# A change to a kernel

A Trainium2 kernel in raw Bass. Each change is traced through the code before it is run; then its result is given, and at the end why.

## The inputs

From the reference program:

~~~python
kernel_name = 'mk_gnn_preln_d2_gnn_r8_0325d6'
~~~

The reference program's inputs, by name, type and shape:

~~~text
x: float32 [6250, 256]
src: int32 [100000]
dst: int32 [100000]
edge_type_2: int32 [100000]
edge_weight: float32 [100000]
L0_gnn_gat_W: float32 [256, 256]
L0_gnn_att_src: float32 [4, 64]
L0_gnn_att_dst: float32 [4, 64]
L0_gnn_gat_bias: float32 [256]
L0_gnn_prelu1_a: float32 [256]
L0_gnn_Wq: float32 [256, 256]
L0_gnn_bq: float32 [256]
L0_gnn_Wk: float32 [256, 256]
L0_gnn_bk: float32 [256]
L0_gnn_Wv: float32 [256, 256]
L0_gnn_bv: float32 [256]
L0_gnn_Wskip: float32 [256, 256]
L0_gnn_bskip: float32 [256]
L0_gnn_prelu2_a: float32 [256]
L1_gnn_W_src: float32 [256, 256]
L1_gnn_W_dst: float32 [256, 256]
L1_gnn_att_src: float32 [2, 8, 32]
L1_gnn_att_dst: float32 [2, 8, 32]
L1_gnn_bias: float32 [256]
L1_gnn_ln1_g: float32 [256]
L1_gnn_ln1_b: float32 [256]
L1_gnn_ln2_g: float32 [256]
L1_gnn_ln2_b: float32 [256]
L1_gnn_ffn_W1: float32 [1024, 256]
L1_gnn_ffn_b1: float32 [1024]
L1_gnn_ffn_W2: float32 [256, 1024]
L1_gnn_ffn_b2: float32 [256]
~~~

## The kernel

This version passes the check below. Parts that the changes do not touch are left out, as marked.

~~~python
import concourse.bass as bass
from concourse import mybir
from contextlib import ExitStack
F32 = mybir.dt.float32
I32 = mybir.dt.int32
BF16 = mybir.dt.bfloat16
ALU = mybir.AluOpType
ACT = mybir.ActivationFunctionType
DVE_ENGINE = mybir.EngineType.DVE
PE_ENGINE = mybir.EngineType.PE
P = 128
N = 6250
E = 100000
D = 256
NB = (N + P - 1) // P
NP = NB * P
NT = (E + P - 1) // P
PAD_NODE = NP - 1
G = 16
HALF = G // 2
VISITS = NT + NB - 1
NBATCH = (VISITS + G - 1) // G
assert NBATCH % 2 == 0
VC = (NBATCH * G + P - 1) // P
NV = VC * P
# ... lines 26 to 32 stand in the diff
H0, H2, FFN = 4, 8, 1024
W0 = D + 2 * H0
W1 = D + 4
W2 = D + 4 * H2
WA = D + 2 * H2
WQ = D + 2
EPS = 1e-5
BIGW = ARENA + NB * 3 * WQ // 2
# ... lines 41 to 65 left out
def spread(ap, n):
    return ap.unsqueeze(2).to_broadcast([ap.shape[0], ap.shape[1], n])
def constants(nc, m):
    with ExitStack() as ctx:
        S = Sems(nc, ctx, "const")
        block = ctx.enter_context(nc.Block())
        @block.gpsimd
        def _(pool):
# ... lines 74 to 77 left out
            nc.gpsimd.iota(m.ints[:, :], [[-G, HB]], base=0, channel_multiplier=1).then_inc(S["iota"], 1)
# ... lines 79 to 90 left out
def visits(nc, m, dram):
    with ExitStack() as ctx:
        S = Sems(nc, ctx, "meta")
# ... lines 94 to 102 left out
        v_end, v_idx, t_idx, blk, blk128 = (sp_.take(VC) for _ in range(5))
        tile_i = sp_.take(VC).bitcast(I32)
        before = sp_.take(NV // 2).bitcast(BF16)
# ... lines 106 to 110 left out
        ps = m.psum
# ... lines 112 to 175 left out
        def _(dve):
# ... lines 177 to 188 left out
                nc.vector.tensor_scalar(before, v_row, v_end[:, c:c + 1], None, ALU.is_gt).then_inc(S["before"], 1)
# ... lines 190 to 194 left out
            nc.vector.tensor_copy(blk128, t_idx).then_inc(S["summed"], 1)
            c_.step(nc.vector.tensor_tensor(blk, v_idx, t_idx, ALU.subtract))
            c_.step(nc.vector.tensor_scalar(blk, blk, float(NB - 1), None, ALU.min))
            dve.wait_ge(S["summed"], 1)
            c_.step(nc.vector.tensor_scalar(blk128, blk, float(P), None, ALU.mult))
            for c in range(VC):
                dve.wait_ge(S["rec"], 16 * (c + 1))
                if c:
                    dve.wait_ge(S["turned"], c)
# ... lines 204 to 225 left out
                dve.wait_ge(S["turned"], c + 1)
# ... lines 227 to 230 left out
                turned = [ps[:, i, 0:P].rearrange("p (k g) -> p k g", g=G) for i in range(5)]
# ... lines 232 to 237 left out
            first, lastd, rel0, blkr = (rows[:, a, :] for a in range(4))
# ... lines 239 to 249 left out
            c_.step(nc.vector.tensor_tensor(cont[:, 1:NV], first[:, 1:NV], lastd[:, 0:NV - 1], ALU.is_equal))
# ... lines 251 to 255 left out
            nc.vector.tensor_copy(firsts[:, 0:NBATCH], by_batch(cont)[:, 0:NBATCH, 0])
            nc.vector.tensor_copy(firsts[:, NBATCH:2 * NBATCH], by_batch(rel0)[:, 0:NBATCH, 0])
# ... lines 258 to 261 left out
class Phase:
    def __init__(self, m, name, heads, table, width, summed, keys, ring):
        self.name, self.H, self.R = name, heads, heads * G
        self.table, self.W, self.WS = table, width, summed
        self.keys = keys
# ... lines 267 to 296 stand in the diff
        return ap.rearrange("p (h g) -> p g h", h=H)
    def column(k, a):
        return m.tables[:, k % TB, a * G:(a + 1) * G]
    def rows_at(k):
        at = k * G % RING
        return X[:, at:at + G, :]
    with ExitStack() as ctx:
        S = Sems(nc, ctx, ph.name)
# ... lines 305 to 313 stand in the diff
                if k >= TB:
                    sp.wait_ge(S["distance"], (k + 1 - TB) * G)
                    sp.wait_ge(S["dotted" if ph.dot else "scaled"], (k + 1 - TB) * G)
                sp.dma_start(m.tables[:, k % TB, :], dram.tables[k, :, :]).then_inc(S[f"tables{k % TB}"], 16)
            def load_onehots(k):
                if k >= 2:
                    sp.wait_ge(S["expanded"], (k - 1) * G if ph.dot else k - 1)
                sp.dma_start(m.onehot_t[:, k % 2, :], dram.onehot_t[k, :, :]).then_inc(S[f"onehot_t{k % 2}"], 16)
            def load_positions(k):
                if k >= 2:
                    sp.wait_ge(S["onehot_t"], k - 1)
                sp.dma_start(m.rel_row.bitcast(BF16)[:, k % 2, :], dram.rel16[k * G * P:(k + 1) * G * P].rearrange("(a n) -> a n", a=1).to_broadcast([P, G * P])).then_inc(S[f"positions{k % 2}"], 16)
            def store_onehots(k):
                sp.wait_ge(S["onehot_t"], k + 1)
                sp.dma_start(dram.onehot_t[k, :, :], m.onehot_t[:, k % 2, :]).then_inc(S[f"onehot_stored{k % 2}"], 16)
            def load_segments(k):
                if k >= 2:
                    sp.wait_ge(S["maxes"], k - 1)
                for h in range(H):
# ... lines 333 to 350 stand in the diff
        @block.gpsimd
        def _(pool):
            for v in range(VISIT_END):
                k, g = divmod(v, G)
                if g == 0:
                    pool.wait_ge(S[f"tables{k % TB}"], (k // TB + 1) * 16)
                if v >= RING:
                    pool.wait_ge(S["summed"], v - RING + 1)
                pool.indirect_dma_start(X[:, v % RING, :], None, ph.table,
                                        bass.IndirectOffsetOnAxis(ap=column(k, 0)[:, g:g + 1].bitcast(I32), axis=0)).then_inc(S[f"rows{v // QUARTER % groups}"], 16)
# ... lines 361 to 378 stand in the diff
                    act.wait_ge(S[f"tables{k % TB}"], (k // TB + 1) * 16)
                if v >= 4:
                    act.wait_ge(S["onehot"], v - 3)
                nc.scalar.activation(m.dist[:, v % 4, :], m.iota[:, :], ACT.Abs, scale=-1.0,
                                     bias=column(k, 1)[:, g:g + 1]).then_inc(S["distance"], 1)
# ... lines 384 to 405 stand in the diff
            def block_of(v, n):
                return nc.values_load_multi_w_load_instructions(
                    m.blocks[0:1, v:v + n], engines=[PE_ENGINE], min_val=0, max_val=NB - 1,
                    skip_runtime_bounds_check_because="visits() keeps them within the blocks")[1]
            def expand(v, blk):
                k, g = divmod(v, G)
                if g == 0:
                    if ph.name == "gat":
                        pe.wait_ge(S["onehot_t"], k + 1)
                    else:
# ... lines 416 to 481 stand in the diff
                if k >= 2:
                    dve.wait_ge(S["expanded"], k - 1)
                    dve.wait_ge(S[f"onehot_stored{k % 2}"], k // 2 * 16)
                nc.vector.tensor_scalar(m.onehot_t[:, k % 2, :], m.rel_row.bitcast(BF16)[:, k % 2, :],
                                        m.pcol[:, 0:1], None, ALU.is_equal).then_inc(S["onehot_t"], 1)
            def dot(v):
                dve.wait_ge(S["expanded"], v + 1)
                landed(dve, v)
                if v >= 2:
# ... lines 491 to 497 stand in the diff
                dve.wait_ge(S["expanded"], k + 1)
# ... lines 499 to 520 stand in the diff
                add_part(k, 2, "with_middle", "taken")
            def type_zero(k):
                dve.wait_ge(S["taken"], k + 1)
                nc.vector.tensor_copy(by_visit(raw), m.both[:, :, 0:H]).then_inc(S["type_zero"], 1)
            def type_one(k):
                dve.wait_ge(S["type_zero"], k + 1)
                nc.vector.copy_predicated(by_visit(raw), column(k, 4).bitcast(I32).unsqueeze(2).to_broadcast([P, G, H]), m.both[:, :, H:2 * H]).then_inc(S["type_one"], 1)
            def leaky(k):
                dve.wait_ge(S["type_one" if ph.typed else "taken"], k + 1)
                nc.vector.scalar_tensor_tensor(raw, raw, 0.2, raw, ALU.mult, ALU.max).then_inc(S["leaky"], 1)
# ... lines 531 to 541 stand in the diff
                if k:
                    dve.wait_ge(S["joined"], k)
                nc.vector.tensor_tensor_scan(ahead, seg_bias(k)[:, 0:P], logit_ps, m.joined_t[0:R, (k + 1) % 2, 64:65], ALU.add, ALU.max).then_inc(S["ahead"], 1)
            def scan_back(k):
                dve.wait_ge(S["ahead"], k + 1)
                nc.vector.tensor_tensor_scan(local[:, ::-1], seg_bias(k)[:, 1:P + 1][:, ::-1], ahead[:, ::-1], -BIG, ALU.add, ALU.max).then_inc(S["local"], 1)
            def ends(k):
                dve.wait_ge(S["local"], k + 1)
                nc.vector.tensor_copy(m.ends[0:R, 0:64].rearrange("p (a n) -> p a n", a=2)[:, :, 0:1],
                                      local[:, 0:P:P - 1].unsqueeze(2)).then_inc(S["ends"], 1)
            def turn_ends(k):
                dve.wait_ge(S["ends"], k + 1)
                nc.vector.transpose(m.ends_t[0:RQ, :], m.ends[0:RQ, :]).then_inc(S["ends_turned"], 1)
            def run_scans(k):
# ... lines 556 to 559 left out
            def from_others(k):
# ... lines 561 to 563 left out
            def join(k):
# ... lines 565 to 567 left out
            def carry(k):
                dve.wait_ge(S["inner"], k + 1)
                nc.vector.tensor_copy(m.joined[0:RQ, 64:96].rearrange("p (h g) -> p h g", h=2),
                                      m.joined[0:RQ, 32:64].rearrange("p (h g) -> p h g", h=2)[:, :, G - 1:G].to_broadcast([RQ, 2, G])).then_inc(S["carry"], 1)
            def turn_joined(k):
                dve.wait_ge(S["carry"], k + 1)
                nc.vector.transpose(m.joined_t[0:RQ, k % 2, :], m.joined[0:RQ, :]).then_inc(S["joined"], 1)
            def join_first(k):
                dve.wait_ge(S["joined"], k + 1)
                nc.vector.scalar_tensor_tensor(with_first, first_b(k), m.joined_t[0:R, k % 2, 0:1], local, ALU.add, ALU.max).then_inc(S["with_first"], 1)
                nc.vector.tensor_tensor(m.grown[0:R, :], m.joined_t[0:R, (k + 1) % 2, 64:65], m.joined_t[0:R, k % 2, 0:1], ALU.subtract).then_inc(S["shrunk"], 1)
            def join_last(k):
                dve.wait_ge(S["with_first"], k + 1)
                nc.vector.scalar_tensor_tensor(seg_max, last_b(k), m.joined_t[0:R, k % 2, 32:33], with_first, ALU.add, ALU.max).then_inc(S["maxes"], 1)
                dve.wait_ge(S["shrunk"], k + 1)
                nc.vector.tensor_scalar(m.growth[0:R, 0:H], m.first_row[0:R, 0:H], m.grown[0:R, 0:1], m.cont[0:R, k:k + 1], ALU.mult, ALU.mult).then_inc(S["growth"], 1)
            def shift(k):
# ... lines 585 to 591 stand in the diff
                dve.wait_ge(S["weights"], k + 1)
                nc.vector.tensor_tensor(m.edge_scale[:, :, 0:H], rows_at(k)[:, :, D:D + H], spread(column(k, 5), H), ALU.mult).then_inc(S["edge_scale"], 1)
            def scale_rows(v):
                k, g = divmod(v, G)
                if g == 0:
                    if ph.typed:
                        dve.wait_ge(S["edge_scale"], k + 1)
                    else:
                        dve.wait_ge(S["weights"], k + 1)
                row = X[:, v % RING, 0:D].rearrange("p (h c) -> p h c", h=H)
                w = m.edge_scale[:, g, 0:H] if ph.typed else X[:, v % RING, D:D + H]
                nc.vector.tensor_tensor(row, row, spread(w, D // H), ALU.mult).then_inc(S["scaled"], 1)
            def rescale(k, blk):
                dve.wait_ge(S["shrink"], k + 1)
                if k:
                    dve.wait_ge(S["added"], k * G)
                if ph.dot:
                    row = m.acc[:, bass.ds(blk * WA, ph.WS)]
                    nc.vector.tensor_scalar(row, row, m.shrink[:, 0:1], None, ALU.mult).then_inc(S["rescaled"], 1)
                    return
                row = m.acc[:, bass.ds(blk * WA, D)].rearrange("p (h c) -> p h c", h=H)
                den = m.acc[:, bass.ds(blk * WA + D, H)]
                nc.vector.tensor_tensor(row, row, spread(m.shrink[:, 0:H], D // H), ALU.mult)
                nc.vector.tensor_tensor(den, den, m.shrink[:, 0:H], ALU.mult).then_inc(S["rescaled"], 1)
            def add(v, blk):
                dve.wait_ge(S["summed"], v + 1)
                if v % G == 0:
                    dve.wait_ge(S["rescaled"], v // G + 1)
                else:
                    dve.wait_ge(S["added"], v)
# ... lines 622 to 659 stand in the diff
    def take(self, *shape):
        n = 1
        for s in shape:
            n *= s
        ap = self.tensor[:, self.at:self.at + n]
        self.at += n
        assert self.at <= self.tensor.shape[1], self.at
        if len(shape) == 2:
            ap = ap.rearrange("p (a b) -> p a b", a=shape[0])
        if len(shape) == 3:
            ap = ap.rearrange("p (a b c) -> p a b c", a=shape[0], b=shape[1])
        return ap
U = 4
def node_blocks(eng, *stages):
    last = max(lag for lag, _ in stages)
# ... lines 675 to 693 left out
def all_landed(eng, S, name):
    for p in range(U):
        eng.wait_ge(S[f"{name}{p}"], 16 * ((NB - p + U - 1) // U))
def use(eng, sem, b, ahead=0):
    if isinstance(b, int):
        if b - ahead >= 0:
            eng.wait_ge(sem, b - ahead + 1)
    else:
        eng.wait_ge(sem, b + (1 - ahead))
# ... lines 703 to 706 left out
def head_mask_into(nc, m, chain, mask, C, heads):
    shift = {64: 6, 32: 5}[C]
# ... lines 709 to 716 left out
def prepare_gat(nc, m, args, sp_):
    w = sp_.take(2, W0)
    raw = sp_.take(2, D)
    turned = sp_.take(2, D)
    att = sp_.take(2, 2)
    mask = sp_.take(2, H0)
    att_m = sp_.take(2, 2 * H0)
    ps = m.psum
    with ExitStack() as ctx:
        S = Sems(nc, ctx, "pgat")
        block = ctx.enter_context(nc.Block())
        @block.sync
        def _(sp):
            sp.dma_start(raw, args.gat_W.rearrange("(c p) n -> p c n", p=P)).then_inc(S["load"], 16)
# ... lines 731 to 734 left out
        def _(pool):
            nc.gpsimd.iota(m.head_int[:, 0:2 * H0], [[P, 2], [-64, H0]], base=0, channel_multiplier=1).then_inc(S["iota"], 1)
# ... lines 737 to 762 left out
            nc.vector.tensor_copy(w[:, :, D:W0], ps[:, 2, 0:16].rearrange("p (k j) -> p k j", k=2)).then_inc(S["done"], 1)
    return w
def layernorm_stats(nc, dve, S, x, st, b, idle, tag="ln"):
# ... lines 766 to 770 left out
def inverse_root(nc, pool, S, m, st, b, tag="ln"):
    use(pool, S[tag + "_var"], b)
    nc.gpsimd.tensor_tensor(st[:, 9:10], st[:, 8:9], m.half[:, :], ALU.pow).then_inc(S[tag + "_rstd"], 1)
def nodes_in(nc, m, args, dram, w, sp_):
    x, h, hT, row, st, rest = sp_.take(U, D), sp_.take(U, D), sp_.take(2, D), sp_.take(U, W0), sp_.take(U, 10), sp_.take(NB, H0)
    tab = m.tab_of(H0)
    ps = m.psum
    with ExitStack() as ctx:
        S = Sems(nc, ctx, "in")
# ... lines 780 to 843 left out
def head_factors(nc, m, dram, H, src_at, dst_at, eps, sp_, name):
    keep, own = sp_.take(NB, H), sp_.take(NB, H)
    at = sp_.at
    t = [sp_.take(NB, H) for _ in range(5)]
    sp_.at = at
# ... lines 849 to 852 left out
        S = Sems(nc, ctx, name)
# ... lines 854 to 867 left out
            nc.vector.tensor_tensor(t[1], t[1], t[2], ALU.subtract).then_inc(S["shifted"], 1)
            dve.wait_ge(S["shifted"], 1)
            nc.vector.tensor_tensor(t[2], t[0], t[2], ALU.subtract).then_inc(S["shifted"], 1)
# ... lines 871 to 878 left out
def prepare_attn(nc, m, args, sp_):
    w, wskip = sp_.take(2, WQ), sp_.take(2, D)
    qrow, gat_b, slope, skip_b = sp_.take(WQ), sp_.take(D), sp_.take(D), sp_.take(D)
    at = sp_.at
    wq, wk, wq_t, wk_t = sp_.take(2, D), sp_.take(2, D), sp_.take(2, D), sp_.take(2, WQ)
    bq, bqs = sp_.take(2), sp_.take(2, P)
    ps = m.psum
    with ExitStack() as ctx:
        S = Sems(nc, ctx, "pattn")
# ... lines 888 to 922 left out
            nc.vector.tensor_scalar(qrow, ps[:, 6, 0:WQ], float(D) ** -0.5, None, ALU.mult).then_inc(S["done"], 1)
    sp_.at = at
# ... lines 925 to 929 left out
def nodes_mid(nc, m, dram, weights, keep, own, sp_):
    w, wskip, qrow, gat_b, slope, skip_b = weights
    h, t1, x1, skip = sp_.take(U, D), sp_.take(U, D), sp_.take(U, W1), sp_.take(U, D)
    t2, low, xT, q, rest = sp_.take(2, D), sp_.take(2, D), sp_.take(2, D), sp_.take(2, WQ), sp_.take(2, WQ)
    tab = m.tab_of(WQ)
    ps = m.psum
    with ExitStack() as ctx:
        S = Sems(nc, ctx, "mid")
# ... lines 938 to 951 left out
                nc.gpsimd.tensor_tensor(by_heads(t2[:, p % 2, :], H0), by_heads(h[:, p, :], H0), spread(one(own[:, bass.ds(b, 1), :]), D // H0), ALU.mult).then_inc(S["own"], 1)
# ... lines 953 to 956 left out
        def _(act):
            def turned(b, p):
# ... lines 959 to 992 left out
        def _(dve):
            def output(b, p):
                use(dve, S["x1"], b, U)
                nc.vector.tensor_tensor(by_heads(t1[:, p, :], H0), by_heads(acc_rows(m, b, 0, D), H0), spread(one(keep[:, bass.ds(b, 1), :]), D // H0), ALU.mult).then_inc(S["kept"], 1)
# ... lines 997 to 1017 left out
            def low_part(b, p):
# ... lines 1019 to 1023 left out
def prepare_typed(nc, m, args, dram, sp_):
# ... lines 1025 to 1027 left out
    at = sp_.at
    ws, wd = sp_.take(2, D), sp_.take(2, D)
    att, mask, att_m = sp_.take(2, 4), sp_.take(2, H2), sp_.take(2, 4 * H2)
    acc = m.acc[:, :].rearrange("p (b w) -> p b w", b=NB)
    ps = m.psum
    with ExitStack() as ctx:
        S = Sems(nc, ctx, "ptyped")
# ... lines 1035 to 1077 left out
            nc.vector.tensor_copy(w[:, :, D:W2], ps[:, 2:4, 0:4 * H2]).then_inc(S["done"], 1)
    sp_.at = at
    return w, wv, bv, slope, per_den, share
def nodes_between(nc, m, args, dram, weights, sp_):
# ... lines 1082 to 1086 left out
    tab = m.tab_of(2 * H2)
    ps = m.psum
    with ExitStack() as ctx:
        S = Sems(nc, ctx, "between")
# ... lines 1091 to 1108 left out
        def _(act):
# ... lines 1110 to 1120 left out
            def turned(b, p):
# ... lines 1122 to 1207 left out
    ps = m.psum
    FC = FFN // P
    with ExitStack() as ctx:
        S = Sems(nc, ctx, "pffn")
# ... lines 1212 to 1232 left out
            nc.vector.tensor_copy(w2_t.rearrange("p (a f) n -> p a (f n)", a=4), ps[:, 4:8, :]).then_inc(S["done"], 1)
    return w1_t, w2_t, b1, rows
def nodes_ffn(nc, m, args, dram, weights, keep, own, sp_):
# ... lines 1236 to 1239 left out
    t1, t2, z, uT, v = (more.take(2, D) for _ in range(5))
    g = more.take(2, FC, P)
    st, st2 = sp_.take(U, 10), sp_.take(U, 10)
    ps = m.psum
    with ExitStack() as ctx:
        S = Sems(nc, ctx, "ffn")
# ... lines 1246 to 1262 left out
                nc.gpsimd.tensor_tensor(by_heads(t2[:, p % 2, :], H2), by_heads(xs[:, p, :], H2), spread(one(own[:, bass.ds(b, 1), :]), D // H2), ALU.mult).then_inc(S["own"], 1)
# ... lines 1264 to 1282 left out
        def _(act):
            def turned(b, p):
# ... lines 1285 to 1322 left out
        def _(dve):
            idle = dve.alloc_register("ffn_idle")
            def attention(b, p):
                use(dve, S["z"], b, 2)
                nc.vector.tensor_tensor(by_heads(t1[:, p % 2, :], H2), by_heads(acc_rows(m, b, 0, D), H2), spread(one(keep[:, bass.ds(b, 1), :]), D // H2), ALU.mult).then_inc(S["kept"], 1)
# ... lines 1328 to 1330 left out
                nc.vector.tensor_tensor(z[:, p % 2, :], t1[:, p % 2, :], t2[:, p % 2, :], ALU.add).then_inc(S["z"], 1)
                use(dve, S["z"], b)
                layernorm_stats(nc, dve, S, z[:, p % 2, :], st[:, p, :], b, idle, "l1")
            def normalize(b, p):
                use(dve, S["l1_rstd"], b)
                nc.vector.tensor_scalar(z[:, p % 2, :], z[:, p % 2, :], st[:, p, 6:7], st[:, p, 9:10], ALU.subtract, ALU.mult).then_inc(S["zn"], 1)
# ... lines 1337 to 1350 left out
            def output(b, p):
                use(dve, S["l2_rstd"], b)
                vacated(dve, S[f"out_stored{p}"], b, p)
                nc.vector.tensor_scalar(o[:, p, :], v[:, p % 2, :], st2[:, p, 6:7], st2[:, p, 9:10], ALU.subtract, ALU.mult).then_inc(S["vn"], 1)
# ... lines 1355 to 1357 left out
def build_program(nc, x, edges, weights, gat_W, att_src0, att_dst0, gat_bias, prelu1, Wq, bq, Wk, bk, Wv, bv, Wskip, bskip, prelu2,
# ... lines 1359 to 1363 left out
    (args.ln1_g, args.ln1_b, args.ln2_g, args.ln2_b, args.W1, args.b1, args.W2, args.b2, args.out) = (ln1_g, ln1_b, ln2_g, ln2_b, ffn1, b1, ffn2, b2, out)
    m, dram = Held(), Held()
    dram.edges, dram.weights = edges, weights
    with ExitStack() as ctx:
        def sb(name, shape, dt=F32):
            return ctx.enter_context(nc.sbuf_tensor(name, shape, dt))
        def dr(name, shape, dt=F32):
            return nc.dram_tensor(name, shape, dt, kind="Internal").ap()
        dram.rel16 = dr("visit_positions", [NV * P], BF16)
        dram.onehot_t = dr("onehots", [NBATCH, P, G * P], BF16)
        dram.scal = dr("visit_scalars", [4, NV])
        dram.tables = dr("edge_tables", [NV // G, P, A * G])
        dram.segs = dr("visit_segments", [NV, SEG])
        dram.joins = dr("visit_joins", [NV // G, 4, 2, G])
        dram.firsts = dr("batch_firsts", [2, NBATCH])
        dram.t0 = dr("table_gat", [NP, W0])
        dram.t1 = dr("table_attn", [NP, W1])
        dram.t2 = dr("table_typed", [NP, W2])
        dram.skip = dr("skip_rows", [NP, D])
        dram.x2 = dr("x_after_layer0", [NP, D])
        dram.h1 = dr("h_layer1", [NP, D])
        m.big = sb("big", [P, BIGW])
# ... lines 1386 to 1392 stand in the diff
        def tab_of(keys):
            whole = m.big[:, ARENA:BIGW] if keys == WQ else small_tab
            return whole.bitcast(BF16)[:, 0:NB * 3 * keys].rearrange("p (b s k) -> p b s k", b=NB, s=3)
        m.tab_of = tab_of
        m.iota, m.pcol, m.ident = sb("iota", [P, P]), sb("pcol", [P, 1]), sb("ident", [P, P])
        m.half, m.ones = sb("half", [P, 1]), sb("ones", [P, P])
        m.ints, m.head_int = sb("ints", [P, HB], I32), sb("head_int", [P, 2 * HB], I32)
        m.first_row = sb("first_row", [P, HB])
# ... lines 1401 to 1408 stand in the diff
        m.joined, m.joined_t = sb("joined", [P, 96]), sb("joined_t", [P, 2, 96])
        m.grown, m.growth, m.shrink = sb("grown", [P, 1]), sb("growth", [P, HB]), sb("shrink", [P, HB])
        m.both, m.edge_scale = sb("both", [P, G, 2 * HB]), sb("edge_scale", [P, G, HB])
        m.weight, m.neg_weight = sb("weight", [P, 2, G]), sb("neg_weight", [P, 2, G])
        m.junk = sb("junk", [P, 2, WQ])
        m.psum = ctx.enter_context(nc.psum_tensor("psum", [P, 8, 512], F32))
        constants(nc, m)
        visits(nc, m, dram)
# ... lines 1417 to 1432 stand in the diff
        nodes_ffn(nc, m, args, dram, w, keep, own, space)
_INS = ["x", "edges", "weights", "L0_gnn_gat_W", "L0_gnn_att_src", "L0_gnn_att_dst", "L0_gnn_gat_bias", "L0_gnn_prelu1_a",
        "L0_gnn_Wq", "L0_gnn_bq", "L0_gnn_Wk", "L0_gnn_bk", "L0_gnn_Wv", "L0_gnn_bv", "L0_gnn_Wskip", "L0_gnn_bskip",
        "L0_gnn_prelu2_a", "L1_gnn_W_src", "L1_gnn_W_dst", "L1_gnn_att_src", "L1_gnn_att_dst", "L1_gnn_bias", "L1_gnn_ln1_g",
        "L1_gnn_ln1_b", "L1_gnn_ln2_g", "L1_gnn_ln2_b", "L1_gnn_ffn_W1", "L1_gnn_ffn_b1", "L1_gnn_ffn_W2", "L1_gnn_ffn_b2"]
# ... lines 1438 to 1448 left out
    given["weights"] = tiled(given["edge_weight"], 0)
# ... lines 1450 to 1460 left out
~~~

## The check

Each version is built for the chip and then run in the instruction-level simulator with its race detector on. The run must end, and the outputs must be finite and agree with the reference within bounds. A version can fail by a data race, a semaphore race, a deadlock, NaN or inf, wrong values, a read of memory that it has not written, or a refusal by the build. The simulator fills memory that was never written with NaN and refuses most reads of bytes that still belong to an earlier tile.

## Change 1, to the kernel above

~~~diff
--- before.py
+++ after.py
@@ -26,7 +26,7 @@
 HB = 8
 A = 6
 SEG = 3 * P + 1
-ARENA = 10400
+ARENA = 11440
 BIG = 1e30
 DST_SCALE = 1e30
 FAR = 1000.0
@@ -267,30 +267,46 @@
         self.dot = name == "attn"
         self.typed = name == "typed"
         self.ring = ring
-        self.masked_at = {"gat": 2, "attn": 4, "typed": 3}[name]
+        self.masked_at = 15 + G - DOT_AHEAD if self.dot else -7
+        self.sum_banks = {"gat": 6, "attn": 4, "typed": 5}[name]
+        self.add_after = 2 if self.typed else 3
         self.X = m.big[:, 0:ring * width].rearrange("p (v w) -> p v w", w=width)
         self.tab = m.tab_of(keys)
-DOT_AHEAD = 28
+DOT_AHEAD = 34
+SCALE_AHEAD = 3
 VISIT_END = NBATCH * G
-LEAD = 2 * G
+FIRST_SLOT = -4 * G
 QUARTER = 4
-TB = 5
+TB = 6
+OB = 8
+def batch_at(slot, offset):
+    k, left = divmod(slot - offset, G)
+    return k + 1 if left == 0 and 0 <= k + 1 < NBATCH else None
 def edge_pass(nc, m, dram, ph):
     H, R, X, K, RING = ph.H, ph.R, ph.X, ph.keys, ph.ring
     RQ = max(R, 32)
     ps = m.psum
     groups = RING // QUARTER
-    SB = 3 if ph.dot else 4
-    exp_banks = (3, 4, 5)
+    SB = ph.sum_banks
     per_bank = G if not ph.typed else G // 2
+    spread_bank = SB
+    logit_at = 0 if ph.dot else per_bank * 3 * K
+    logit_ps = ps[0:R, 7 if ph.dot else 6, logit_at:logit_at + P]
+    max_at = P if ph.dot else 0
+    max_ps = ps[:, 7, max_at:max_at + R]
+    grow_ps = ps[:, 7, max_at + R:max_at + R + H]
+    shifted, raw = m.shifted[:, 0:R], m.raw[:, 0:R]
+    def logit(k):
+        return m.logit[:, k % 2, 0:R]
     def sum_ps(v):
         return ps[:, v % SB, 0:ph.WS]
-    def expanded_at(g):
-        return ps[:, 4 + g // per_bank, (g % per_bank) * 3 * K:(g % per_bank + 1) * 3 * K]
-    logit_ps = ps[0:R, 6, 0:P]
-    max_ps = ps[:, 6, P:P + R]
-    grow_ps = ps[:, 7, 0:H]
-    logit, shifted, raw = m.logit[:, 0:R], m.shifted[:, 0:R], m.raw[:, 0:R]
+    def dot_ps(v):
+        return ps[:, SB + v % 3, 0:K]
+    def spread_ps(g):
+        return ps[:, spread_bank + g // per_bank, (g % per_bank) * 3 * K:(g % per_bank + 1) * 3 * K]
+    def spread_part(s):
+        banks = ps[:, spread_bank:spread_bank + G // per_bank, 0:per_bank * 3 * K]
+        return banks.rearrange("p a (g s k) -> p a g s k", s=3, k=K)[:, :, :, s, :]
     def by_head(ap):
         return ap.rearrange("p (h g) -> p h g", h=H)
     def by_visit(ap):
@@ -305,9 +321,6 @@
         block = ctx.enter_context(nc.Block())
         def landed(eng, v):
             eng.wait_ge(S[f"rows{v // QUARTER % groups}"], (v // RING + 1) * QUARTER * 16)
-        def batch_at(v):
-            k, g = (v + G) // G, v % G
-            return k if 0 <= k < NBATCH else None, g
         @block.sync
         def _(sp):
             def load_tables(k):
@@ -333,18 +346,18 @@
                     sp.dma_start(m.seg[h * G:(h + 1) * G, k % 2, :], dram.segs[k * G:(k + 1) * G, :]).then_inc(S[f"segments{k % 2}"], 16)
                 for q in range(RQ // 32):
                     sp.dma_start(m.joins[32 * q:32 * q + 1, k % 2, :], dram.joins[k:k + 1, :, :, :].rearrange("k a t g -> k (a t g)")).then_inc(S[f"joins{k % 2}"], 16)
-            load_tables(0)
-            load_tables(1)
+            for k in range(3):
+                load_tables(k)
             for k in range(NBATCH):
                 if ph.name == "gat":
                     load_positions(k)
                 else:
                     load_onehots(k)
                 load_segments(k)
-                if k + 2 < NBATCH:
-                    load_tables(k + 2)
                 if ph.name == "gat":
                     store_onehots(k)
+                if k + 3 < NBATCH:
+                    load_tables(k + 3)
             if ph.name == "gat":
                 sp.wait_ge(S["onehot_stored0"], NBATCH // 2 * 16)
                 sp.wait_ge(S["onehot_stored1"], NBATCH // 2 * 16)
@@ -361,18 +374,19 @@
         @block.scalar
         def _(act):
             def weigh(k):
+                act.wait_ge(S["shifted"], k + 1)
+                if ph.dot:
+                    nc.scalar.activation(m.weight[:, k % 2, 0:G], shifted, ACT.Exp).then_inc(S["weights"], 1)
+                else:
+                    nc.scalar.activation(rows_at(k)[:, :, D:D + H], by_visit(shifted), ACT.Exp).then_inc(S["weights"], 1)
                 act.wait_ge(S["grown"], k + 1)
                 if k:
                     act.wait_ge(S["rescaled"], k)
                 nc.scalar.activation(m.shrink[:, 0:H], grow_ps, ACT.Exp, scale=m.first_hot[:, k:k + 1]).then_inc(S["shrink"], 1)
-                act.wait_ge(S["shifted"], k + 1)
                 if ph.dot:
-                    nc.scalar.activation(m.weight[:, k % 2, 0:G], shifted, ACT.Exp).then_inc(S["weights"], 1)
                     act.wait_ge(S["weights"], k + 1)
                     nc.scalar.activation(m.neg_weight[:, k % 2, 0:G], m.weight[:, k % 2, 0:G], ACT.Copy, scale=-1.0).then_inc(S["neg"], 1)
                     act.wait_ge(S["neg"], k + 1)
-                else:
-                    nc.scalar.activation(rows_at(k)[:, :, D:D + H], by_visit(shifted), ACT.Exp).then_inc(S["weights"], 1)
             def distance(v):
                 k, g = divmod(v, G)
                 if g == 0:
@@ -384,22 +398,22 @@
             def onehot(v):
                 k, g = divmod(v, G)
                 act.wait_ge(S["distance"], v + 1)
-                if v >= 4:
-                    act.wait_ge(S["summed"], v - 3)
+                if v >= OB:
+                    act.wait_ge(S["summed"], v + 1 - OB)
                 if ph.dot:
-                    nc.scalar.activation(m.onehot[:, v % 4, :], m.dist[:, v % 4, :], ACT.Relu,
+                    nc.scalar.activation(m.onehot[:, v % OB, :], m.dist[:, v % 4, :], ACT.Relu,
                                          scale=m.neg_weight[:, k % 2, g:g + 1], bias=m.weight[:, k % 2, g:g + 1]).then_inc(S["onehot"], 1)
                 else:
-                    nc.scalar.activation(m.onehot[:, v % 4, :], m.dist[:, v % 4, :], ACT.Relu,
+                    nc.scalar.activation(m.onehot[:, v % OB, :], m.dist[:, v % 4, :], ACT.Relu,
                                          scale=-1.0, bias=m.ones[:, 0:1]).then_inc(S["onehot"], 1)
-            weigh_at = G - 1 if ph.dot else G - 2
-            for v in range(-LEAD, VISIT_END):
-                if 0 <= v + 3 < VISIT_END and v + 3 >= 0:
+            weigh_at = G - 1 if ph.dot else ph.masked_at + 20
+            for v in range(FIRST_SLOT, VISIT_END):
+                if 0 <= v + 3 < VISIT_END:
                     distance(v + 3)
                 if v >= 0:
                     onehot(v)
-                k, g = batch_at(v)
-                if k is not None and g == weigh_at:
+                k = batch_at(v, weigh_at)
+                if k is not None:
                     weigh(k)
         @block.tensor
         def _(pe):
@@ -416,66 +430,67 @@
                         pe.wait_ge(S[f"onehot_t{k % 2}"], (k // 2 + 1) * 16)
                     if not ph.dot and k:
                         pe.wait_ge(S["taken"], k)
+                        pe.wait_ge(S["ahead"], k)
                 onehot_t = m.onehot_t[:, k % 2, g * P:(g + 1) * P]
                 if ph.dot:
                     if v >= 3:
                         pe.wait_ge(S["dotted"], v - 2)
                     for s in range(3):
-                        last = nc.tensor.matmul(ps[:, exp_banks[v % 3], 0:K], onehot_t, ph.tab[:, bass.ds(blk, 1), s, :].rearrange("p a k -> p (a k)"),
+                        last = nc.tensor.matmul(dot_ps(v), onehot_t, ph.tab[:, bass.ds(blk, 1), s, :].rearrange("p a k -> p (a k)"),
                                                 start=(s == 0), stop=(s == 2))
                     last.then_inc(S["expanded"], 1)
                     return
-                last = nc.tensor.matmul(expanded_at(g), onehot_t, ph.tab[:, bass.ds(blk, 1), :, :].rearrange("p a s k -> p (a s k)"), start=True, stop=True)
+                last = nc.tensor.matmul(spread_ps(g), onehot_t, ph.tab[:, bass.ds(blk, 1), :, :].rearrange("p a s k -> p (a s k)"), start=True, stop=True)
                 if g == G - 1:
                     last.then_inc(S["expanded"], 1)
             def turn_logits(k):
                 pe.wait_ge(S["logits"], k + 1)
-                nc.tensor.transpose(logit_ps, logit, m.ident[:, :]).then_inc(S["turned"], 1)
+                if ph.dot and k:
+                    pe.wait_ge(S["shrink"], k)
+                nc.tensor.transpose(logit_ps, logit(k), m.ident[:, :]).then_inc(S["turned"], 1)
             def turn_max(k):
                 pe.wait_ge(S["maxes"], k + 1)
+                if k:
+                    pe.wait_ge(S["shrink"], k)
                 nc.tensor.transpose(max_ps, m.seg_max[0:R, :], m.ident[0:R, 0:R]).then_inc(S["max_turned"], 1)
                 pe.wait_ge(S["growth"], k + 1)
-                if k:
-                    pe.wait_ge(S["shrink"], k)
                 nc.tensor.matmul(grow_ps, m.ones[0:R, :], m.growth[0:R, 0:H], start=True, stop=True).then_inc(S["grown"], 1)
-            blks = ()
-            for v in range(-2 * LEAD, VISIT_END):
+            for v in range(FIRST_SLOT, VISIT_END):
                 if ph.dot:
-                    u = v + DOT_AHEAD + 1
+                    u = v + DOT_AHEAD + 2
                     if 0 <= u < VISIT_END:
                         if u % 4 == 0:
                             blks = block_of(u, 4)
                         expand(u, blks[u % 4])
-                else:
-                    k, g = (v + 2 * G) // G, v % G
-                    if 0 <= k < NBATCH and 4 <= g < 12:
-                        u = k * G + 2 * (g - 4)
-                        if g % 2 == 0:
-                            blks = block_of(u, 4)
-                        for i in range(2):
-                            expand(u + i, blks[(u + i) % 4])
                 if v >= 0:
                     pe.wait_ge(S["onehot"], v + 1)
                     if not ph.dot:
                         pe.wait_ge(S["scaled"], v + 1)
                     if v >= SB:
                         pe.wait_ge(S["added"], v + 1 - SB)
-                    nc.tensor.matmul(sum_ps(v), m.onehot[:, v % 4, :], X[:, v % RING, 0:ph.WS], start=True, stop=True).then_inc(S["summed"], 1)
-                k, g = batch_at(v)
+                    nc.tensor.matmul(sum_ps(v), m.onehot[:, v % OB, :], X[:, v % RING, 0:ph.WS], start=True, stop=True).then_inc(S["summed"], 1)
+                if not ph.dot:
+                    for i in range(4):
+                        k = batch_at(v, i - 14)
+                        if k is not None:
+                            blks = block_of(k * G + 4 * i, 4)
+                            for j in range(4):
+                                expand(k * G + 4 * i + j, blks[j])
+                k = batch_at(v, ph.masked_at + 2)
                 if k is not None:
-                    if g == ph.masked_at + 2:
-                        turn_logits(k)
-                    if g == ph.masked_at + 9:
-                        turn_max(k)
+                    turn_logits(k)
+                k = batch_at(v, ph.masked_at + (12 if ph.dot else 13))
+                if k is not None:
+                    turn_max(k)
         @block.vector
         def _(dve):
             seg_bias, first_b, last_b = (lambda k: m.seg[0:R, k % 2, 0:P + 1]), (lambda k: m.seg[0:R, k % 2, P + 1:2 * P + 1]), (lambda k: m.seg[0:R, k % 2, 2 * P + 1:SEG])
             ahead, local, with_first, seg_max = m.ahead[0:R, :], m.local[0:R, :], m.with_first[0:R, :], m.seg_max[0:R, :]
             def joins(k):
                 return m.joins[0:RQ, k % 2, :].rearrange("p (a n) -> p a n", a=4)
-            def blocks_of(k):
+            def block_of(v, n):
                 return nc.values_load_multi_w_load_instructions(
-                    m.blocks[0:1, k * G:(k + 1) * G], engines=[DVE_ENGINE], min_val=0, max_val=NB - 1,
+                    m.blocks[0:1, v:v + n], engines=[DVE_ENGINE], min_val=0, max_val=NB - 1,
                     skip_runtime_bounds_check_because="visits() keeps them within the blocks")[1]
             def transposed_onehot(k):
                 dve.wait_ge(S[f"positions{k % 2}"], (k // 2 + 1) * 16)
@@ -491,7 +506,7 @@
                     dve.wait_ge(S["dotted"], v - 1)
                 if v % G == 0 and v:
                     dve.wait_ge(S["logits"], v // G)
-                nc.vector.tensor_tensor_reduce(out=m.junk[:, v % 2, 0:K], in0=ps[:, exp_banks[v % 3], 0:K], in1=X[:, v % RING, 0:K], scale=1.0,
+                nc.vector.tensor_tensor_reduce(out=m.junk[:, v % 2, 0:K], in0=dot_ps(v), in1=X[:, v % RING, 0:K], scale=1.0,
                                                scalar=0.0, op0=ALU.mult, op1=ALU.add,
                                                accum_out=m.raw[:, v % G:v % G + 1]).then_inc(S["dotted"], 1)
             def source_logits(k):
@@ -499,22 +514,17 @@
                 for q in range(0, G, QUARTER):
                     landed(dve, k * G + q)
                 if ph.typed:
-                    parts = ps[:, 4:6, 0:8 * 3 * K].rearrange("p a (g s k) -> p a g s k", s=3, k=K)
-                    both = m.both.rearrange("p (a g) k -> p a g k", a=2)
                     own = rows_at(k).rearrange("p (a g) w -> p a g w", a=2)[:, :, :, D:D + 2 * H]
-                    nc.vector.tensor_tensor(both, own, parts[:, :, :, 0, :], ALU.add).then_inc(S["with_high"], 1)
-                    return
-                parts = ps[:, 4, 0:G * 3 * K].rearrange("p (g s k) -> p g s k", s=3, k=K)
-                nc.vector.tensor_tensor(by_visit(raw), rows_at(k)[:, :, D:D + H], parts[:, :, 0, :], ALU.add).then_inc(S["with_high"], 1)
+                    nc.vector.tensor_tensor(m.both.rearrange("p (a g) k -> p a g k", a=2), own, spread_part(0), ALU.add).then_inc(S["with_high"], 1)
+                else:
+                    nc.vector.tensor_tensor(by_visit(raw), rows_at(k)[:, :, D:D + H], spread_part(0)[:, 0], ALU.add).then_inc(S["with_high"], 1)
             def add_part(k, s, after, done):
                 dve.wait_ge(S[after], k + 1)
                 if ph.typed:
-                    parts = ps[:, 4:6, 0:8 * 3 * K].rearrange("p a (g s k) -> p a g s k", s=3, k=K)
                     both = m.both.rearrange("p (a g) k -> p a g k", a=2)
-                    nc.vector.tensor_tensor(both, both, parts[:, :, :, s, :], ALU.add).then_inc(S[done], 1)
-                    return
-                parts = ps[:, 4, 0:G * 3 * K].rearrange("p (g s k) -> p g s k", s=3, k=K)
-                nc.vector.tensor_tensor(by_visit(raw), by_visit(raw), parts[:, :, s, :], ALU.add).then_inc(S[done], 1)
+                    nc.vector.tensor_tensor(both, both, spread_part(s), ALU.add).then_inc(S[done], 1)
+                else:
+                    nc.vector.tensor_tensor(by_visit(raw), by_visit(raw), spread_part(s)[:, 0], ALU.add).then_inc(S[done], 1)
             def middle_part(k):
                 add_part(k, 1, "with_high", "with_middle")
             def low_part(k):
@@ -531,11 +541,11 @@
             def masked(k):
                 if ph.dot:
                     dve.wait_ge(S["dotted"], (k + 1) * G)
-                    nc.vector.tensor_tensor(logit, raw, column(k, 2), ALU.add).then_inc(S["logits"], 1)
+                    nc.vector.tensor_tensor(logit(k), raw, column(k, 2), ALU.add).then_inc(S["logits"], 1)
                 else:
                     dve.wait_ge(S["leaky"], k + 1)
                     mask = column(k, 2).unsqueeze(1).to_broadcast([P, H, G])
-                    nc.vector.tensor_tensor(by_head(logit), by_head(raw), mask, ALU.add).then_inc(S["logits"], 1)
+                    nc.vector.tensor_tensor(by_head(logit(k)), by_head(raw), mask, ALU.add).then_inc(S["logits"], 1)
             def scan_ahead(k):
                 dve.wait_ge(S["turned"], k + 1)
                 dve.wait_ge(S[f"segments{k % 2}"], (k // 2 + 1) * 16 * H)
@@ -585,7 +595,7 @@
                 dve.wait_ge(S["max_turned"], k + 1)
                 if not ph.dot:
                     nc.vector.tensor_tensor(rows_at(k)[:, :, D + H:D + 2 * H], by_visit(max_ps), spread(column(k, 3), H), ALU.mult)
-                nc.vector.tensor_tensor(shifted, logit, max_ps, ALU.subtract).then_inc(S["shifted"], 1)
+                nc.vector.tensor_tensor(shifted, logit(k), max_ps, ALU.subtract).then_inc(S["shifted"], 1)
             def edge_scale(k):
                 if not ph.typed:
                     return
@@ -622,38 +632,45 @@
                 row = m.acc[:, bass.ds(blk * WA, ph.WS)]
                 nc.vector.tensor_tensor(row, row, sum_ps(v), ALU.add).then_inc(S["added"], 1)
             c = ph.masked_at
-            summing = {"gat": [(0, 0, source_logits), (0, 1, middle_part), (1, 0, low_part), (1, 1, leaky), (c, 0, masked)],
-                       "attn": [(c - 1, 1, masked)],
-                       "typed": [(0, 0, source_logits), (0, 1, middle_part), (1, 0, low_part), (1, 1, type_zero), (2, 0, type_one), (2, 1, leaky), (c, 0, masked)]}[ph.name]
-            parts = summing + [
-                (c + 3, 0, scan_ahead), (c + 3, 1, scan_back), (c + 4, 0, ends), (c + 4, 1, turn_ends), (c + 5, 0, run_scans), (c + 5, 1, from_others),
-                (c + 6, 0, join), (c + 6, 1, carry), (c + 7, 0, turn_joined), (c + 7, 1, join_first), (c + 8, 0, join_last),
-                (c + 10, 0, shift)]
+            summing = {"gat": [(c - 2, 0, source_logits), (c - 2, 1, middle_part), (c - 1, 0, low_part), (c - 1, 1, leaky), (c, 0, masked)],
+                       "attn": [(c, 1, masked)],
+                       "typed": [(c - 3, 0, source_logits), (c - 3, 1, middle_part), (c - 2, 0, low_part), (c - 2, 1, type_zero), (c - 1, 0, type_one), (c - 1, 1, leaky), (c, 0, masked)]}[ph.name]
+            joining = [(c + 6, 0, scan_ahead), (c + 6, 1, scan_back), (c + 7, 0, ends), (c + 7, 1, turn_ends)]
+            if ph.dot:
+                joining += [(c + 8, 0, run_scans), (c + 8, 0, from_others), (c + 8, 1, join), (c + 8, 1, carry),
+                            (c + 9, 0, turn_joined), (c + 9, 1, join_first), (c + 10, 0, join_last), (c + 16, 0, shift)]
+            else:
+                joining += [(c + 8, 0, run_scans), (c + 8, 1, from_others), (c + 9, 0, join), (c + 9, 1, carry),
+                            (c + 10, 0, turn_joined), (c + 10, 1, join_first), (c + 11, 0, join_last), (c + 17, 0, shift)]
+            ones = [(-18, 1, transposed_onehot)] if ph.name == "gat" else []
+            parts = ones + summing + joining
             nc.vector.memset(m.acc[:, :], 0.0).then_inc(S["cleared"], 1)
             nc.vector.memset(m.joined_t[:, 1, 64:65], -BIG).then_inc(S["cleared"], 1)
             dve.wait_ge(S["cleared"], 2)
-            blks, first = (), ()
-            for v in range(-3 * G, VISIT_END + 1):
-                if not ph.dot and 0 <= v + 2 < VISIT_END:
-                    if (v + 2) % G == 0:
-                        edge_scale((v + 2) // G)
-                    scale_rows(v + 2)
-                if ph.dot and 0 <= v + DOT_AHEAD < VISIT_END:
-                    dot(v + DOT_AHEAD)
-                if ph.name == "gat" and v % G == 2 and 0 <= v // G + 2 < NBATCH:
-                    transposed_onehot(v // G + 2)
-                k, g = batch_at(v)
+            L = ph.add_after
+            for v in range(FIRST_SLOT, VISIT_END + L):
+                if ph.dot:
+                    if 0 <= v + DOT_AHEAD < VISIT_END:
+                        dot(v + DOT_AHEAD)
+                elif 0 <= v + SCALE_AHEAD < VISIT_END:
+                    if (v + SCALE_AHEAD) % G == 0:
+                        edge_scale((v + SCALE_AHEAD) // G)
+                    scale_rows(v + SCALE_AHEAD)
                 for at, place, part in parts:
-                    if k is not None and (at, place) == (g, 0):
+                    k = batch_at(v, at)
+                    if place == 0 and k is not None:
                         part(k)
-                if v >= 1:
-                    add(v - 1, blks[(v - 1) % G])
+                u = v - L
+                if u >= 0:
+                    if u % 4 == 0:
+                        blks = block_of(u, 4)
+                    if u % G == 0:
+                        rescale(u // G, blks[0])
+                    add(u, blks[u % 4])
                 for at, place, part in parts:
-                    if k is not None and (at, place) == (g, 1):
+                    k = batch_at(v, at)
+                    if place == 1 and k is not None:
                         part(k)
-                if v >= 0 and v % G == 0 and v < VISIT_END:
-                    blks = blocks_of(v // G)
-                    rescale(v // G, blks[0])
 class Space:
     def __init__(self, tensor, at=0):
         self.tensor, self.at = tensor, at
@@ -1386,7 +1403,7 @@
         m.arena = m.big[:, 0:ARENA]
         m.acc = sb("acc", [P, NB * WA])
         m.blocks = sb("blocks", [1, NV], I32)
-        kept = Space(m.big[:, :], 16384)
+        kept = Space(m.big[:, :], 64 * W2)
         small_tab = kept.take(NB * 3 * H2)
         m.rel_row = kept.take(2, G * P // 2)
         m.self_logit = kept.take(NB, 4 * H2)
@@ -1401,8 +1418,8 @@
         m.first_hot, m.cont = sb("first_hot", [P, NBATCH]), sb("cont", [P, NBATCH])
         m.tables, m.seg, m.joins = sb("tables", [P, TB, A * G]), sb("seg", [P, 2, SEG]), sb("joins", [P, 2, 4 * 2 * G])
         m.onehot_t = sb("onehot_t", [P, 2, G * P], BF16)
-        m.onehot, m.dist = sb("onehot", [P, 4, P]), sb("dist", [P, 4, P])
-        m.raw, m.logit, m.shifted = sb("raw", [P, P]), sb("logit", [P, P]), sb("shifted", [P, P])
+        m.onehot, m.dist = sb("onehot", [P, OB, P]), sb("dist", [P, 4, P])
+        m.raw, m.logit, m.shifted = sb("raw", [P, P]), sb("logit", [P, 2, P]), sb("shifted", [P, P])
         m.ahead, m.local, m.with_first, m.seg_max = sb("ahead", [P, P]), sb("local", [P, P]), sb("with_first", [P, P]), sb("seg_max", [P, P])
         m.ends, m.ends_t = sb("ends", [P, 64]), sb("ends_t", [P, 64])
         m.runs, m.outer = sb("runs", [P, 68]), sb("outer", [P, 64])
@@ -1417,16 +1434,16 @@
         space = Space(m.arena)
         w = prepare_gat(nc, m, args, space)
         nodes_in(nc, m, args, dram, w, space)
-        edge_pass(nc, m, dram, Phase(m, "gat", H0, dram.t0, W0, W0, H0, 48))
+        edge_pass(nc, m, dram, Phase(m, "gat", H0, dram.t0, W0, W0, H0, 64))
         space = Space(m.arena)
         keep, own = head_factors(nc, m, dram, H0, 0, H0, 1e-16, space, "fgat")
         w = prepare_attn(nc, m, args, space)
         nodes_mid(nc, m, dram, w, keep, own, space)
-        edge_pass(nc, m, dram, Phase(m, "attn", 1, dram.t1, W1, WQ, WQ, 40))
+        edge_pass(nc, m, dram, Phase(m, "attn", 1, dram.t1, W1, WQ, WQ, 44))
         space = Space(m.arena)
         w = prepare_typed(nc, m, args, dram, space)
         nodes_between(nc, m, args, dram, w, space)
-        edge_pass(nc, m, dram, Phase(m, "typed", H2, dram.t2, W2, WA, 2 * H2, 48))
+        edge_pass(nc, m, dram, Phase(m, "typed", H2, dram.t2, W2, WA, 2 * H2, 64))
         space = Space(m.arena)
         keep, own = head_factors(nc, m, dram, H2, 0, 2 * H2, 0.0, space, "ftyped")
         w = prepare_ffn(nc, m, args, space)
~~~

### Trace

1. Inventory, in diff order.
   - ARENA goes 10400→11440.
   - The Phase offsets, sum_banks, DOT_AHEAD 34, TB 6 and OB 8 are new. So is `batch_at`.
   - The PSUM map is redrawn, and logit gets two buffers.
   - SP preloads three tables, and `load_tables(k + 3)` comes after the store.
   - ACT `weigh` is reordered. The onehot ring becomes 8.
   - PE expansions move, `turn_logits` gets a new wait, `turn_max` waits for shrink before its transpose, and `max_ps` and `grow_ps` now sit in bank 7.
   - The DVE schedule moves: rescale and add lag by 2 or 3, and `block_of` loads four.
   - `kept` starts at 64*W2, and the rings become 64, 44 and 64.

2. SBUF total in bytes.
   - NB=49, so BIGW=11440+49*3*258/2=30403 words, 121612 B. acc is 53312. NBATCH=52 and NV=896, so blocks is 3584. Sum 178508.
   - Small constants 1672, first_hot and cont 416, tables 2304, seg 3080, joins 1024, onehot_t 8192. Sum 195196.
   - onehot 4096, dist 2048, raw/logit/shifted 2048, scan rows 2048, ends 512, runs/outer 528. Sum 206476.
   - joined 1152, grown/growth/shrink 68, both/edge_scale 1536, weights 256, junk 2064. Sum 211552.
   - The Trainium skill's SBUF page gives about 208 KiB usable. It fits with about 1,200 B left.

3. Does any ring overrun its region? gat 64*264=16896. typed 64*288=18432, exactly the start of `kept`. attn 44*260=11440, exactly ARENA, where its table starts. `kept` ends at 18432+1176+2048+1568=23224, under 30403. The space `more` is set up on omitted lines. Nothing printed overlaps.

4. Timing rule: `batch_at(slot, offset)` places batch k at slot 16(k-1)+offset. For gat this gives expand(k) at 16k-30..-27, source_logits 16k-25, masked 16k-23, turn_logits 16k-21, scan_ahead 16k-17, join_last 16k-12, turn_max 16k-10, shift 16k-6, weigh 16k-3. For k=0 the earliest slot is -34, after FIRST_SLOT -64. For k=51 all are below 832.

5. Deadlock in gat? expand(k) waits `S["ahead"], k`, given at 16k-33. scale_rows(16k) at DVE slot 16k-3 waits weights, whose shifted comes at 16k-6. `add` at slot u+3 waits PE slot u. PE at v waits `added` v-5, met at DVE slot v-3. ACT onehot(v) waits summed v-7. Every dependency points backwards.

6. Deadlock in attn? Offset c=-3. expand(u) runs at PE slot u-36 and dot(v) at DVE slot v-34. Its landed group reaches v+3, whose gather waits summed index v-41, seven slots earlier. turn_logits at 16k-17 waits shrink of batch k-1, issued by ACT at 16k-17 after onehot(16k-17), which needs only older sums. SP's `load_tables(k + 3)` waits for distance of batch k-3, ACT slot 16k-36, before PE needs onehots k+1 at 16k-20. No cycle appears.

7. Table and row reuse. Batches 3, 4 and 5 fill unused table slots. Batch 6 waits distance and scaled (or dotted) ≥16. In attn masked(0) reads column 2 after dotted, but distance 15 needs onehot(11), hence weights of batch 0, hence logits. In gat, gather v waits summed v-63. Each rows semaphore gets the next round only after a sum that needed landed rows. Both close.

8. PSUM map. gat: sums 0-5, spread 0..192 and logits 192..320 in bank 6, max 0..64 and grow 64..68 in bank 7. typed: sums 0-4, spread in 5 and 6, logits 384..512 of bank 6, max 0..128 and grow 128..136 of bank 7. attn: sums 0-3, dots 4-6, and logit, max and grow all in bank 7. All columns fit 512.

9. Bank 6 in gat: expand(k) waits taken and ahead of k-1. turn_logits waits logits, which follows the last read of the spread. No reader is open during a write.

10. Bank 7: ACT reads `grow_ps` after `act.wait_ge(S["shifted"], k + 1)`, so it follows DVE's read of `max_ps`. The next turn_max waits shrink k. Those pairs are ordered.

11. Is the remaining pair ordered: the grow matmul against DVE's `max_ps` read? PE issues `transpose(max_ps, ...).then_inc(S["max_turned"], 1)`, waits only `S["growth"], k + 1`, then writes `grow_ps`. DVE's shift waits only `S["max_turned"], k + 1`, then reads `max_ps`. growth comes from join_last, before shift. Neither side waits for the other: no wait on grown in shift, none on shifted in PE. In the old map max was in bank 6 and grow in bank 7.

12. Could another DVE wait imply the matmul is done? For gat k=1, turn_max is at PE slot 6, after the sum of visit 6. Shift is at DVE slot 10, place 0, before add(7). The last add is add(6), at slot 9, satisfied by the sum that precedes turn_max. For k=0 (slots -10 and -6) there are no adds. source_logits(1) at -9 waits expanded 2, issued at PE slots -14..-11, also earlier. transposed_onehot and scale_rows give nothing later. The gap stays open for gat.

13. Same question elsewhere. attn: dot(16k+31) at slot 16k-3 waits an expansion from PE slot 16k-5, after turn_max at 16k-7, so it is ordered until dots run out. At k=51 it is open. typed: lag 2 lets add(16k-9) order later batches, but k=0 has no add. So the ordering elsewhere is incidental.

14. The bytes differ, but both accesses use all 128 partitions of bank 7. The Trainium skill's PSUM page says a TensorE write and a VectorE read in one bank and quadrant collide even at disjoint columns, and tells authors to guard by bank. In practice DVE's slots may delay shift past the short matmul, so whether the values suffer is uncertain. Order alone does not exclude it.

15. Other reuse: `logit(k)` alternates and is overwritten only by masked(k+2), after shift(k). shrink is guarded by rescaled. The dist ring of 4 is guarded by onehot. onehot slots are guarded by summed.

16. Weighing: space, rings, tables and deadlock close by arithmetic. The one open point is bank 7, where the grow matmul and shift's read have no ordering in the first gat batch. A detector that treats banks as the conflict unit should report it first; one that needs overlap in time might not. The forecast is a PSUM bank conflict.

Verdict before the run: it fails with a data race (chance of passing: 36 in 100).

### Result

The version failed with a data race.

~~~text
PsumBankConflict: PSUM bank conflict (core 0): DVE READ(psum) and the earlier PE WRITE(psum) both use PSUM bank 7, partitions 0-31, and nothing orders them: the earlier instruction is PE instruction #323 and engine DVE is only synchronized with PE instructions through #322.
Prior Instruction I-10281 :  PE Matmult wait:S[gat_growth]>=1 out=[dt.float32@psum_set+3648:[[4096, 128], [1, 4]]] in=[dt.float32@growth_set:[[8, 64], [1, 4]], dt.float32@ones_set:[[128, 64], [1, 128]]] start_tensor_calc=True stop_tensor_calc=True tile_size=(64, 128) tile_position=(0, 0)  update:S[gat_grown]++1
Current Instruction I-23177 : DVE TensorTensor wait:S[gat_max_turned]>=1 out=[dt.float32@big_set+260:[[30403, 128], [264, 16], [1, 4]]] in=[dt.float32@psum_set+3584:[[4096, 128], [1, 16], [16, 4]], dt.float32@tables_set+48:[[576, 128], [1, 16], [0, 4]]] op=AluOpType.mult 
~~~

## Trying a fix

Step 11 found it. PE #323 is the `gat_grown` matmul; DVE, having waited only `gat_max_turned`, is synchronized through #322, the transpose, when its mult reads bank 7. A repair needs a `grown` wait before `shift`'s first read, covering all three phases and keeping the bank layout.

~~~diff
--- before.py
+++ after.py
@@ -594,4 +594,5 @@
             def shift(k):
                 dve.wait_ge(S["max_turned"], k + 1)
+                dve.wait_ge(S["grown"], k + 1)
                 if not ph.dot:
                     nc.vector.tensor_tensor(rows_at(k)[:, :, D + H:D + 2 * H], by_visit(max_ps), spread(column(k, 3), H), ALU.mult)
~~~

The wait puts both of shift's reads of `max_ps` after the matmul into `grow_ps`. It closes no cycle: that matmul needs only growth from the earlier join_last and shrink of the preceding batch. The next grown increment follows shrink k, hence shifted k and this wait, so the count is safe too. The remaining risk is a fault in the later attn or typed pass, or in left-out lines, that the first stop hid. Chance of passing: 85 in 100.

The patched version failed with a data race.

~~~text
RaceCondition: Single-core race (core 0)
WRITE(edge_scale) without proper synchronization with prior op READ(edge_scale) which is DVE instruction #7792, but this WRITE is only synchronized with DVE instructions through #7791.
Prior Instruction I-109346 : DVE TensorTensor out=[dt.float32@big_set+4320:[[30403, 128], [1, 256]]] in=[dt.float32@big_set+4320:[[30403, 128], [1, 256]], dt.float32@edge_scale_set+120:[[128, 128], [1, 8], [0, 32]]] op=AluOpType.mult  update:S[typed_scaled]++1
Current Instruction I-109357 : DVE TensorTensor wait:S[typed_weights]>=2 out=[dt.float32@edge_scale_set:[[128, 128], [1, 128]]] in=[dt.float32@big_set+4864:[[30403, 128], [288, 16], [1, 8]], dt.float32@tables_set+176:[[576, 128], [1, 16], [0, 8]]] op=AluOpType.mult  update:S[typed_edge_scale]++1
~~~

### A second try, on top of the first

The bank 7 fault is gone; gat and attn completed, and typed now shows another that it hid. The prior op's offsets are 4320 = 15*288 and 120 = 15*8, so `scale_rows(15)`, DVE #7792, reads `edge_scale`; `edge_scale(1)`, waiting `typed_weights>=2`, overwrites it while DVE is synchronized through #7791. Weights cover DVE only through `shift(1)`. In the new order shift is at slot 10, `scale_rows(15)` at 12 and `edge_scale(1)` at 13; formerly shift stood at 13, after `scale_rows(15)`. Moving shift to `c + 17` with SCALE_AHEAD 3 set it off. Same-engine order does not suffice here. A repair must wait for all `k * G` scalings before the overwrite; waiting in `edge_scale` keeps the new schedule.

~~~diff
--- before.py
+++ after.py
@@ -602,4 +602,6 @@
                     return
                 dve.wait_ge(S["weights"], k + 1)
+                if k:
+                    dve.wait_ge(S["scaled"], k * G)
                 nc.vector.tensor_tensor(m.edge_scale[:, :, 0:H], rows_at(k)[:, :, D:D + H], spread(column(k, 5), H), ALU.mult).then_inc(S["edge_scale"], 1)
             def scale_rows(v):
~~~

Before `edge_scale(k)`, exactly k*G scalings have been issued on DVE, so the wait is met by earlier instructions and cannot deadlock; the next increment follows it in the same stream. The other typed reuses close: `both` and `raw` through taken and ahead into expanded, `logit` through weights. What remains is the rest of the typed pass and the left-out lines after it, which the run has not reached. Chance of passing: 86 in 100.

The patched version passed the check.

The run confirms both waits together; the first wait alone carried the run past the bank report into the typed pass, the second was not run alone, and the patched version was not run on a chip. They cure both faults as the check reports them; the first gives up the overlap of `shift` with the grow matmul, and the second makes DVE wait for its own last scaling. A wait on `grown` alone in `shift` would do. "with SCALE_AHEAD 3" is too much: at 2, `scale_rows(15)`, slot 13, still follows `shift(1)`, slot 10.

## Why change 1 failed

A read of a PSUM bank and another engine's write to that bank must be ordered, either one first, where they share a quadrant, disjoint columns included; the rule comes from the first message and the Trainium skill's PSUM page. Separate banks protected this pair before. By the second message, a compute instruction's SBUF overwrite needs a wait or an explicit drain that covers the last earlier read, even on one engine. For the bank, a chip would be harmed whenever the two accesses overlap in time; how often is not run. For `edge_scale` no harm on a chip is shown: VectorE's queue is a strict FIFO and `add(10)` stands between `scale_rows(15)` and `edge_scale(1)`, so there the wait may do no more than satisfy the check.

The trace in hindsight. Steps 11 and 12 decided the first fault, and the result settles the doubt in steps 14 and 16: the checker needs only a missing order in one bank. Step 15 leaves `edge_scale` out of its list of reuse, so "The one open point is bank 7" in step 16 proves false. Step 3's "Nothing printed overlaps" is too strong: the attn table fills words 11440 to 30403 of `big`, and `kept` at 18432 to 23224 lies inside it. The kernel before the change shares that space in the same way, and neither fault depends on it. The first failing run stopped before the attn k=51 and typed k=0 gaps of step 13; the `grown` wait in the shared `shift` closes them in the patched version.

To carry over. When a change packs two PSUM results into one bank, check that a reader of the first and the matmul writing the second are ordered, by a wait on either side, above all in the first and last batches, where other traffic may not supply the order. When it moves a step whose semaphore also ordered a buffer's reuse, check that reuse again, on one engine too.
